# A change to a kernel

A Trainium2 kernel in raw Bass. Each change is traced through the code before it is run; then its result is given, and at the end why.

## The inputs

From the reference program:

~~~python
kernel_name = 'mk_perceiver_d2_seqx_r8_276f8c'
~~~

The reference program's inputs, by name, type and shape:

~~~text
x: float32 [8, 64, 512]
ctx_4096: float32 [8, 1601, 512]
L0_xattn_Wq: float32 [512, 4096]
L0_xattn_bq: float32 [4096]
L0_xattn_Wkv: float32 [512, 2048]
L0_xattn_bkv: float32 [2048]
L0_xattn_Wo: float32 [4096, 512]
L0_xattn_bo: float32 [512]
L0_attn_W_in: float32 [2048, 512]
L0_attn_conv_w: float32 [1024, 4]
L0_attn_conv_b: float32 [1024]
L0_attn_W_x: float32 [64, 1024]
L0_attn_W_dt: float32 [1024, 32]
L0_attn_b_dt: float32 [1024]
L0_attn_A_log: float32 [1024, 16]
L0_attn_D: float32 [1024]
L0_attn_W_out: float32 [512, 1024]
L0_ffn_weight: float32 [512, 512]
L0_ffn_bias: float32 [512]
L1_attn_wq: float32 [512, 512]
L1_attn_wk: float32 [512, 512]
L1_attn_wv: float32 [512, 512]
L1_attn_wo: float32 [512, 512]
L1_ffn_w_gate: float32 [8, 170, 64]
L1_ffn_w_up: float32 [8, 170, 64]
L1_ffn_w_down: float32 [8, 64, 170]
~~~

## The kernel

This version passes the check below. Parts that the changes do not touch are left out, as marked.

~~~python
from contextlib import ExitStack
import numpy as np
import concourse.bass as bass
from concourse import mybir
from concourse.alu_op_type import AluOpType as ALU
F32 = mybir.dt.float32
F32R = mybir.dt.float32r
ACT = mybir.ActivationFunctionType
AX_X = mybir.AxisListType.X
AX_XY = mybir.AxisListType.XY
P = 128
class Scope:
    def __init__(self, nc, name):
        self.nc, self.name, self.stack, self.sems = nc, name, ExitStack(), []
# ... lines 15 to 22 left out
    def sb(self, name, shape, dt=F32):
        return self.stack.enter_context(self.nc.sbuf_tensor(f"{self.name}_{name}", shape, dt))
    def ps(self, name, shape):
        return self.stack.enter_context(self.nc.psum_tensor(f"{self.name}_{name}", shape, F32))
    def sem(self, name):
        self.sems.append(self.nc.alloc_semaphore(f"{self.name}_{name}"))
        return self.sems[-1]
# ... lines 30 to 33 left out
def product(nc, out, left, right, first, last):
    nc.tensor.matmul(out, left[0], right[0], start=first, stop=False)
    nc.tensor.matmul(out, left[0], right[1], start=False, stop=False)
    return nc.tensor.matmul(out, left[1], right[0], start=False, stop=last)
# ... lines 38 to 41 left out
class Context:
    def __init__(self, nc, scope, ctx_t):
        self.nc, self.ctx_t = nc, ctx_t
        _, _, KC, self.S = ctx_t.shape
        self.SE = self.S + self.S % 2
        self.TILES = even_tiles(self.SE)
        self.raw = scope.sb("raw", [P, 2, KC, self.TILES[0][1]])
        self.hi, self.lo = scope.sb("hi", [P, KC, self.SE], F32R), scope.sb("lo", [P, KC, self.SE], F32R)
        self.loaded = [scope.sem(f"loaded{t}") for t in range(len(self.TILES))]
        self.pad_set, self.hi_set, self.lo_set = (scope.sem(n) for n in ("pad_set", "hi_set", "lo_set"))
    def parts(self, t):
        c, w = self.TILES[t]
        w = min(w, self.S - c)
        return self.raw[:, t % 2, :, 0:w], self.hi[:, :, c:c + w], self.lo[:, :, c:c + w]
    def load(self, sp, b, t):
        c, w = self.TILES[t]
        w = min(w, self.S - c)
        sp.dma_start(self.raw[:, t % 2, :, 0:w], self.ctx_t[b][:, :, c:c + w]).then_inc(self.loaded[t], 16)
    def split_first(self, pool):
        for part in (self.hi, self.lo):
            self.nc.gpsimd.memset(part[:, :, self.S:self.SE].bitcast(F32), 0.0).then_inc(self.pad_set, 1)
        pool.wait_ge(self.pad_set, 2)
        for t in range(len(self.TILES)):
            pool.wait_ge(self.loaded[t], 16)
            src, hi, lo = self.parts(t)
            self.nc.gpsimd.tensor_scalar(hi, src, 1.0, 1.0, ALU.mult, ALU.mult).then_inc(self.hi_set, 1)
# ... lines 68 to 76 stand in the diff
        self.wv_hi, self.wv_lo = scope.sb("wv_hi", [P, KC, 2 * D], F32R), scope.sb("wv_lo", [P, KC, 2 * D], F32R)
        self.wk_in = [scope.sem(f"wk_in{i}") for i in range(2)]
# ... lines 79 to 88 stand in the diff
                      ).then_inc(self.wk_split, 1)
        pool.wait_ge(self.wv_in, 16)
        split_on_pool(self.nc, pool, self.wv_hi[:, :, :], self.wv_lo[:, :, :], self.wv_raw[:, :, :], self.hi_set, 2
                      ).then_inc(self.wv_split, 1)
        pool.wait_ge(self.wk_in[1], 16)
        split_on_pool(self.nc, pool, self.wk_hi[:, 1], self.wk_lo[:, 1], self.wk_raw[:, 1], self.hi_set, 3
                      ).then_inc(self.wk_split, 1)
class OutputInputs:
    def __init__(self, scope, context, early, o_dram, wo):
        B, _, _, GL = o_dram.shape
        G, H = wo.shape[2:]
        self.o_dram, self.wo = o_dram, wo
        space = context.raw[:, :, :, :].rearrange("p s k c -> p (s k c)")
        self.o_raw = space[:, 0:B * GL].rearrange("p (b n) -> p b n", b=B)
        self.w_raw = [space[:, B * GL:B * GL + 2 * H].rearrange("p (g n) -> p g n", g=2),
                      early.wv_raw[:, :, :].rearrange("p k n -> p (k n)").rearrange("p (g n) -> p g n", g=2)]
        self.arrived = scope.sem("arrived")
    def load(self, sp, j):
# ... lines 107 to 113 stand in the diff
    NQ = q_dram.shape[3]
    NU = NQ // P
    SE, TILES = context.SE, context.TILES
    NC = -(-S // P)
    NG = -(-NC // 2)
    NT = len(TILES)
    SCALE = float(D) ** -0.5
    PIECES = [(0, 2), (2, 4), (4, 6), (6, NG)]
# ... lines 122 to 125 left out
    KV_TILES = NKV * NT + NKV // 2 * NG
    def key_at(j):
        return j // 2 * (2 * NT + NG) + j % 2 * NT
    def value_at(j):
        return key_at(j - j % 2) + 2 * NT
# ... lines 131 to 138 left out
            group(B - 1, j, True)
        tail(B - 1)
    def has_keys(j, last):
        return not (last and j == NKV - 1)
    with Scope(nc, "xa") as sc:
# ... lines 144 to 150 stand in the diff
        st = sc.sb("st", [P, 2, NG, NQ, 2])
        pt_hi, pt_lo = sc.sb("pt_hi", [P, NC, NQ], F32R), sc.sb("pt_lo", [P, NC, NQ], F32R)
        mx, sums = sc.sb("mx", [P, 2, NQ]), sc.sb("sums", [P, 2, NQ])
        sum_hi, sum_lo = sc.sb("sum_hi", [P, NQ], F32R), sc.sb("sum_lo", [P, NQ], F32R)
        nmx = sc.sb("nmx", [P, NU])
# ... lines 156 to 174 stand in the diff
        sub_set, exp_set, hi_set, sum_part, sum_set, lo_set, lo_dve = (
            sc.sem(n) for n in ("sub_set", "exp_set", "hi_set", "sum_part", "sum_set", "lo_set", "lo_dve"))
        sum_hi_set, sum_lo_set = sc.sem("sum_hi_set"), sc.sem("sum_lo_set")
        o_full, sum_full, rden_set, on_set, o_free = (
            sc.sem(n) for n in ("o_full", "sum_full", "rden_set", "on_set", "o_free"))
        o_out = [sc.sem(f"o_out{i}") for i in range(2)]
        block = sc.block()
        def scored(j, p):
            a, z = PIECES[p]
            if z < NG:
                return st[:, j % 2, a:z, :, :]
            return st[0:rows(NC - 1), j % 2, a:z, :, 0:1]
        def by_chunk(t, p):
            a, z = PIECES[p]
            if z < NG:
                return t[:, 2 * a:2 * z, :].rearrange("p (g c) q -> p g c q", c=2)
            return t[0:rows(NC - 1), NC - 1:NC, :].unsqueeze(2)
        def d_ps(j, alone=False):
            if alone:
# ... lines 194 to 200 left out
        def _(sp):
            def weights(b, j):
                sp.wait_ge(wk_split, unit(b, j) - 1)
                sp.dma_start(wk_raw[:, j % 2], wk[j % NKV]).then_inc(wk_in[j % 2], 16)
                sp.wait_ge(q_split, unit(b, j) - 1)
                sp.dma_start(q_raw[:, j % 2], q_dram[b + j // NKV, j % NKV]).then_inc(q_in[j % 2], 16)
                if j % 2 == 0:
                    sp.wait_ge(wv_split, b * (NKV // 2) + j // 2)
                    sp.dma_start(wv_raw[:, :, :], wv[j % NKV // 2]).then_inc(wv_in, 16)
            def store(b, j):
                sp.wait_ge(o_free, unit(b, j) + 1)
                apart(sp, passed_sp)
                sp.dma_start(o_dram[b, j], o_sb[:, j % 2]).then_inc(o_out[j % 2], 16)
            def group(b, j, last):
                if not last or j + 2 < NKV:
                    weights(b, j + 2)
                if j == 2 and not last:
                    for t in range(2):
                        sp.wait_ge(ctx_lo_set, b * NT + NT - 1 + t)
                        context.load(sp, b + 1, t)
                store(b, j - 1)
                if j == NKV - 2 and not last:
                    for t in range(2, NT):
                        sp.wait_ge(ctx_lo_set, b * NT + NT + t - 1)
                        context.load(sp, b + 1, t)
                if j == NKV - 2 and last:
                    sp.wait_ge(o_out[0], (b * (NKV // 2) + j // 2 + 1) * 16)
                    sp.wait_ge(ctx_lo_set, B * NT)
# ... lines 229 to 240 stand in the diff
                sp.wait_ge(o_out[i], (B * NKV // 2 + 1) * 16)
        @block.gpsimd
        def _(pool):
            def halves(hi, lo, src, count):
                apart(pool, passed)
                nc.gpsimd.tensor_scalar(hi, src, 1.0, 1.0, ALU.mult, ALU.mult).then_inc(w_hi_set, 1)
                pool.wait_ge(w_hi_set, count)
                return nc.gpsimd.tensor_tensor(lo, src, hi.bitcast(F32), ALU.subtract)
            def count(b, j, kind):
                return b * (2 * NKV + NKV // 2) + j // 2 * 5 + j % 2 * 3 + kind + 1
            def key_weights(b, j):
                pool.wait_ge(wk_in[j % 2], (b * (NKV // 2) + j // 2 + 1) * 16)
                pool.wait_ge(kv_full, b * KV_TILES + key_at(j - 2) + NT)
                halves(wk_hi[:, j % 2], wk_lo[:, j % 2], wk_raw[:, j % 2], count(b, j, 0)).then_inc(wk_split, 1)
                pool.wait_ge(q_in[j % 2], (b * (NKV // 2) + j // 2 + 1) * 16)
                pool.wait_ge(s_full, unit(b, j - 1) * NG)
                halves(q_hi[:, j % 2], q_lo[:, j % 2], q_raw[:, j % 2], count(b, j, 1)).then_inc(q_split, 1)
            def value_weights(b, j):
                pool.wait_ge(wv_in, (b * (NKV // 2) + j // 2 + 1) * 16)
                pool.wait_ge(kv_full, b * KV_TILES + value_at(j - 2) + NG)
                halves(wv_hi[:, :, :], wv_lo[:, :, :], wv_raw[:, :, :], count(b, j, 2)).then_inc(wv_split, 1)
            def split_ctx(b, n):
                for t, (c, w) in enumerate(TILES):
                    pool.wait_ge(ctx_in[t], (n + 1) * 16)
                    used = min(NG, -(-(c + w) // (2 * P)))
                    pool.wait_ge(kv_full, b * KV_TILES + value_at(NKV - 2) + used)
                    apart(pool, passed)
                    raw, hi, lo = context.parts(t)
                    nc.gpsimd.tensor_scalar(hi, raw, 1.0, 1.0, ALU.mult, ALU.mult).then_inc(ctx_hi_set, 1)
                    pool.wait_ge(ctx_hi_set, n * NT + t + 1)
                    nc.gpsimd.tensor_tensor(lo, raw, hi.bitcast(F32), ALU.subtract).then_inc(ctx_lo_set, 1)
            def low(b, j, start=0):
                for p in range(start, NP):
                    pool.wait_ge(hi_set, unit(b, j) * NP + p + 1)
                    nc.gpsimd.tensor_tensor(by_chunk(pt_lo, p), scored(j, p).rearrange("p g q c -> p g c q"),
                                            by_chunk(pt_hi, p).bitcast(F32), ALU.subtract).then_inc(lo_set, 1)
            def sum_low(b, j):
                pool.wait_ge(sum_hi_set, unit(b, j) + 1)
                nc.gpsimd.tensor_tensor(sum_lo[:, :], sums[:, 1, :], sum_hi[:, :].bitcast(F32),
                                        ALU.subtract).then_inc(sum_lo_set, 1)
            def first():
                for i in range(2):
                    pool.wait_ge(q_in[i], 16)
                    halves(q_hi[:, i], q_lo[:, i], q_raw[:, i], 4 + i).then_inc(q_split, 1)
                nc.gpsimd.memset(ones_r[:, :].bitcast(F32), 1.0)
                nc.gpsimd.memset(st[:, :, NG - 1, :, :], 0.0).then_inc(ready, 1)
                group(0, 0, False)
            def group(b, j, last):
                if not last or j + 2 < NKV:
                    key_weights(b, j + 2)
                low(b, j, 1 if last and j == NKV - 1 else 0)
                sum_low(b, j)
                if j == NKV - 2 and not last:
# ... lines 294 to 298 left out
        def _(pe):
            def key_tile(b, j, t):
                c, w = TILES[t]
                n = key_at(j) + t
                if t == 0:
                    pe.wait_ge(wk_split, unit(b, j) + 1)
                if j % NKV == 0:
                    at = b + j // NKV
                    pe.wait_ge(ctx_lo_set, at * NT + t + 1)
                pe.wait_ge(kv_free, b * KV_TILES + n + 1)
# ... lines 309 to 312 left out
                end.then_inc(kv_full, 1)
            def value_tile(b, j, g):
                n = value_at(j) + g
                if g == 0:
                    pe.wait_ge(wv_split, b * (NKV // 2) + j // 2 + 1)
                pe.wait_ge(kv_free, b * KV_TILES + n + 1)
                for c in range(2 * g, min(2 * g + 2, NC)):
                    for kc in range(KC):
                        s = slice(c * P, c * P + rows(c))
                        o = (c % 2) * 2 * D
                        end = product(nc, kv_ps[0:rows(c), n % 2, o:o + 2 * D],
                                      (ctx_hi[:, kc, s], ctx_lo[:, kc, s]),
                                      (wv_hi[:, kc, :], wv_lo[:, kc, :]), kc == 0, kc == KC - 1)
                end.then_inc(kv_full, 1)
            def scores(b, j):
                pe.wait_ge(q_split, unit(b, j) + 1)
                seen = -1
                for g in range(NG):
                    pe.wait_ge(s_free, free_before(b, j, g))
                    for c in range(2 * g, min(2 * g + 2, NC)):
                        r = rows(c)
                        t = (c * P + r - 1) // TILES[0][1]
                        if t > seen:
                            pe.wait_ge(kv_free, b * KV_TILES + key_at(j) + t + 3)
# ... lines 337 to 354 left out
            def attend(b, j, between=None, alone=False):
                pe.wait_ge(on_set, unit(b, j) + 1)
                pe.wait_ge(kv_free, b * KV_TILES + value_at(j) + NG + 2)
                d = slice((j % 2) * D, (j % 2 + 1) * D)
                for p, (a, z) in enumerate(PIECES):
                    if between and p == NP - 1:
                        between()
                    if not alone:
                        pe.wait_ge(lo_set, unit(b, j) * NP + p + 1)
                    elif p == 0:
                        pe.wait_ge(lo_dve, 1)
                    else:
                        pe.wait_ge(lo_set, unit(b, j) * NP + p)
                    for c in range(2 * a, min(2 * z, NC)):
                        r = rows(c)
                        end = product(nc, o_ps[:, j % 2, 0:NQ], (v_hi[0:r, c, d], v_lo[0:r, c, d]),
                                      (pt_hi[0:r, c], pt_lo[0:r, c]), c == 0, c == NC - 1)
                    if alone and p == 1:
                        denominators(b, j, True).then_inc(sum_full, 1)
                if alone:
                    end.then_inc(o_full, 1)
# ... lines 376 to 382 stand in the diff
            def group(b, j, last, alone=False):
                scores(b, j)
                keys = list(range(NT)) if has_keys(j, last) else []
                if j % 2:
                    attend(b, j - 1, lambda: turn_maxima(b, j))
# ... lines 388 to 396 left out
                if j % 2 == 0:
                    if not alone:
                        attend(b, j - 1)
                    for g in range(NG):
                        value_tile(b, j, g)
            drive(pe, first, group, lambda b: attend(b, NKV - 1, alone=True))
        @block.scalar
        def _(act):
            def key_tile(b, j, t):
                c, w = TILES[t]
                n = key_at(j) + t
                act.wait_ge(kv_full, b * KV_TILES + n + 1)
                nc.scalar.activation(k_hi[:, c:c + w], kv_ps[:, n % 2, 0:w], ACT.Identity,
                                     bias=bk_sb[:, j % NKV:j % NKV + 1]).then_inc(kv_hi, 1)
            def value_tile(b, j, g):
                n = value_at(j) + g
                act.wait_ge(kv_full, b * KV_TILES + n + 1)
                m = min(2, NC - 2 * g)
                r = rows(2 * g)
                nc.scalar.activation(v_hi[0:r, 2 * g:2 * g + m, :],
                                     kv_ps[0:r, n % 2, 0:m * 2 * D].rearrange("p (c d) -> p c d", c=m),
                                     ACT.Copy).then_inc(kv_hi, 1)
            def copies(b, j, start, until):
                for g in range(start, until):
                    m = min(2, NC - 2 * g)
                    r = rows(2 * g)
                    act.wait_ge(s_full, unit(b, j) * NG + g + 1)
# ... lines 424 to 431 left out
            def exponential(b, j, p):
                t = scored(j, p)
                act.wait_ge(sub_set, unit(b, j) * NP + p + 1)
                nc.scalar.activation(t, t, ACT.Exp, scale=SCALE).then_inc(exp_set, 1)
            def high(b, j, p):
                act.wait_ge(exp_set, unit(b, j) * NP + p + 1)
                act.wait_ge(o_full, unit(b, j) + 1)
                nc.scalar.activation(by_chunk(pt_hi, p), scored(j, p).rearrange("p g q c -> p g c q"),
                                     ACT.Copy).then_inc(hi_set, 1)
            def sum_high(b, j):
                n = unit(b, j)
                act.wait_ge(sum_set, n + 1)
                if n > 0:
                    act.wait_ge(o_full, n + 1)
                nc.scalar.activation(sum_hi[:, :], sums[:, 1, :], ACT.Copy).then_inc(sum_hi_set, 1)
            def with_bias(b, j):
                act.wait_ge(on_set, unit(b, j) + 3)
                nc.scalar.activation(o_sb[:, j % 2], o_sb[:, j % 2], ACT.Identity,
                                     bias=bv_sb[:, j:j + 1]).then_inc(o_free, 1)
            def first():
                act.wait_ge(bias_in, 32)
# ... lines 453 to 458 stand in the diff
                    if not alone:
                        high(b, j - 1, 0)
                    copies(b, j, 3, NG)
                    if not alone:
                        sum_high(b, j - 1)
                        high(b, j - 1, 1)
                    key_tile(b, j + 1, 0)
                    if not alone:
                        high(b, j - 1, 2)
                    key_tile(b, j + 1, 1)
                    if not alone:
                        high(b, j - 1, 3)
# ... lines 471 to 483 stand in the diff
                        value_tile(b, j, g)
                        if g == 2:
                            sum_high(b, j)
                elif has_keys(j, last):
                    copies(b, j, 0, NG)
                    diagonal(b, j)
                    key_tile(b, j + 1, 0)
                    with_bias(b, j - 1)
                    exponential(b, j, 0)
                    key_tile(b, j + 1, 1)
                    exponential(b, j, 1)
                    key_tile(b, j + 1, 2)
                    exponential(b, j, 2)
                    exponential(b, j, 3)
                    key_tile(b, j + 1, 3)
                else:
                    copies(b, j, 0, NG)
                    diagonal(b, j)
                    for p in range(NP):
                        exponential(b, j, p)
# ... lines 504 to 509 left out
        def _(dve):
            def key_tile(b, j, t):
                c, w = TILES[t]
                n = key_at(j) + t
                dve.wait_ge(kv_hi, b * KV_TILES + n + 1)
                nc.vector.scalar_tensor_tensor(
                    out=k_lo[:, c:c + w], in0=kv_ps[:, n % 2, 0:w], scalar=bk_sb[:, j % NKV:j % NKV + 1],
                    in1=k_hi[:, c:c + w].bitcast(F32), op0=ALU.add, op1=ALU.subtract).then_inc(kv_free, 1)
            def value_tile(b, j, g):
                n = value_at(j) + g
                m = min(2, NC - 2 * g)
                r = rows(2 * g)
                dve.wait_ge(kv_hi, b * KV_TILES + n + 1)
                nc.vector.tensor_tensor(v_lo[0:r, 2 * g:2 * g + m, :],
                                        kv_ps[0:r, n % 2, 0:m * 2 * D].rearrange("p (c d) -> p c d", c=m),
                                        v_hi[0:r, 2 * g:2 * g + m, :].bitcast(F32),
                                        ALU.subtract).then_inc(kv_free, 1)
            def over_chunks(out, j, a, z, op):
                return nc.vector.tensor_reduce(out, st[:, j % 2, a:z, :, :].rearrange("p g q c -> p q g c"), AX_XY, op)
            def maxima(b, j, h):
                n = unit(b, j)
                first, r = m_ps[:, 1, :], rows(NC - 1)
                if h == 0:
                    dve.wait_ge(s_free, n * NG + 3 + NSLOT)
# ... lines 534 to 538 left out
                dve.wait_ge(s_free, n * NG + 6 + NSLOT)
                over_chunks(mx[:, 0, :], j, 3, 6, ALU.max).then_inc(mx_step, 1)
                dve.wait_ge(s_free, n * NG + NG + NSLOT)
                dve.wait_ge(mx_step, n * 3 + 1)
                nc.vector.tensor_tensor(first[0:r], first[0:r], st[0:r, j % 2, NG - 1, :, 0], ALU.max).then_inc(mx_step, 1)
# ... lines 544 to 555 left out
            def summed(b, j):
                dve.wait_ge(exp_set, unit(b, j) * NP + NP)
                dve.wait_ge(sum_lo_set, unit(b, j))
                over_chunks(sums[:, 1, :], j, 0, NG, ALU.add).then_inc(sum_set, 1)
# ... lines 560 to 576 left out
            def normalise(b, j, alone=False):
# ... lines 578 to 582 left out
                nc.vector.reciprocal(rden[:, :], d_ps(j, alone)).then_inc(rden_set, 1)
# ... lines 584 to 587 left out
                nc.vector.tensor_tensor(o_sb[:, j % 2], o_ps[:, j % 2, 0:NQ], rden[:, :], ALU.mult).then_inc(on_set, 1)
            def first():
                dve.sem_inc(kv_free, 2)
# ... lines 591 to 595 left out
                dve.wait_ge(bias_in, 32)
# ... lines 597 to 639 left out
class Chain:
    def __init__(self, eng, sem, start=0):
        self.eng, self.sem, self.count = eng, sem, start
# ... lines 643 to 646 left out
def layernorm_transposed(nc, name, x_sb, xt_hi, xt_lo, ident, load=None, prepare=None, arrival=None, first_weights=None,
                         eps=1e-5):
    _, RT, H = x_sb.shape
    KC = H // P
# ... lines 651 to 720 left out
class RowNorm:
    def __init__(self, nc, scope, x_sb, xt_hi, xt_lo, ident, place=None, slots=None, eps=1e-5):
        self.nc, self.x_sb, self.xt_hi, self.xt_lo, self.ident, self.place, self.eps = (
            nc, x_sb, xt_hi, xt_lo, ident, place, eps)
        _, RT, H = x_sb.shape
        self.RT, self.KC = RT, H // P
        self.slots = slots or RT
        self.xn = scope.sb("xn", [P, self.slots, H])
        self.stats, self.mv = scope.sb("stats", [P, RT, 6]), scope.sb("mv", [P, RT, 2])
        self.std, self.rstd = scope.sb("std", [P, RT]), scope.sb("rstd", [P, RT])
        self.eps_sb, self.root = scope.sb("eps", [P, 1]), scope.sb("root", [P, 1])
        self.eps_set, self.x_set, self.stats_set, self.var_set, self.std_set, self.rstd_set, self.xn_set, self.turned, \
            self.xt_hi_set, self.xt_lo_set = (
                scope.sem(n) for n in ("eps_set", "x_set", "stats_set", "var_set", "std_set", "rstd_set",
                                       "xn_set", "turned", "xt_hi_set", "xt_lo_set"))
# ... lines 736 to 765 left out
    def high(self, act, r):
        act.wait_ge(self.turned, r + 1)
        self.nc.scalar.activation(self.rows(self.xt_hi, r), self.bank(r), ACT.Copy).then_inc(self.xt_hi_set, 1)
# ... lines 769 to 774 left out
def split_on_pool(nc, pool, hi, lo, src, hi_set, count):
    nc.gpsimd.tensor_scalar(hi, src, 1.0, 1.0, ALU.mult, ALU.mult).then_inc(hi_set, 1)
    pool.wait_ge(hi_set, count)
    return nc.gpsimd.tensor_tensor(lo, src, hi.bitcast(F32), ALU.subtract)
class Arrival:
    def __init__(self, nc, scope, x, identity, x_sb, ident, ones):
        self.nc, self.x, self.identity, self.x_sb, self.ident, self.ones = nc, x, identity, x_sb, ident, ones
        self.RT = x_sb.shape[1]
        self.x_in, self.ident_in = [scope.sem(f"x_in{r}") for r in range(self.RT)], scope.sem("ident_in")
# ... lines 784 to 790 left out
class FirstWeights:
    def __init__(self, nc, scope, raw, hi, lo, arrived, hi_set, lo_set):
        self.nc, self.arrived, self.hi_set, self.lo_set = nc, arrived, hi_set, lo_set
        KC = raw.shape[1]
        self.parts = [tuple(t[:, h * KC // 2:(h + 1) * KC // 2] for t in (raw, hi, lo)) for h in range(2)]
        self.hi_half, self.lo_half = scope.sem("hi_half"), scope.sem("lo_half")
    def high(self, act):
        act.wait_ge(self.arrived, 16)
        for raw, hi, _ in self.parts:
            self.nc.scalar.activation(hi, raw, ACT.Copy).then_inc(self.hi_half, 1)
        act.sem_inc(self.hi_set, 1)
    def low_half(self, pool):
        raw, hi, lo = self.parts[0]
        pool.wait_ge(self.hi_half, 1)
        self.nc.gpsimd.tensor_tensor(lo, raw, hi.bitcast(F32), ALU.subtract).then_inc(self.lo_half, 1)
    def low_rest(self, dve):
        raw, hi, lo = self.parts[1]
        dve.wait_ge(self.hi_half, 2)
        dve.wait_ge(self.lo_half, 1)
        self.nc.vector.tensor_tensor(lo, raw, hi.bitcast(F32), ALU.subtract).then_inc(self.lo_set, 1)
def queries(nc, x_sb, ident, xt_hi, xt_lo, wq, bq, q_dram, context, early, arrival):
    NKV, _, KC, GD = wq.shape
    D = P
    G = GD // D
    B = q_dram.shape[0]
    R = xt_hi.shape[2]
    with Scope(nc, "q") as sc:
# ... lines 818 to 821 left out
        bias_in = sc.sem("bias_in")
# ... lines 823 to 825 left out
        q_out = early.q_out
        first_weights = FirstWeights(nc, sc, raw[:, 0], w_hi[:, 0], w_lo[:, 0], w_in[0], w_hi_set, w_lo_set)
        def load(sp):
# ... lines 829 to 831 left out
            sp.dma_start(bq_sb[:, :], bq).then_inc(bias_in, 16)
# ... lines 833 to 840 left out
        def _(sp):
# ... lines 842 to 847 left out
            for t in range(2, len(context.TILES)):
                sp.wait_ge(context.lo_set, t - 1)
                context.load(sp, 0, t)
            early.load(sp)
        def evacuate(act, j0, i):
            act.wait_ge(q_out[i], (j0 + 2) * 8)
# ... lines 854 to 859 left out
            act.dma_start(q_dram[:, j0 + i].rearrange("b d n -> d b n"),
                          q_sb[:, i].rearrange("p b g l -> p b (g l)")).then_inc(q_out[i], 16)
        @block.scalar
        def _(act):
            act.sem_inc(q_out[0], 16)
            act.sem_inc(q_out[1], 16)
            act.wait_ge(bias_in, 16)
# ... lines 867 to 888 left out
        def _(pe):
            pe.sem_inc(q_full, 2 * G)
            pe.sem_inc(q_set, G)
            with pe.Fori(0, NKV // 2) as h:
                j0 = 2 * h
                for i in range(2):
                    pe.wait_ge(w_lo_set, j0 + i + 1)
                    for g in range(G):
                        pe.wait_ge(q_set, (j0 + i) * G + g + 1)
                        for k in range(KC):
                            end = product(nc, q_ps[:, g, :],
# ... lines 900 to 905 stand in the diff
    L = GL // G
    RT = B * L // P
    with Scope(nc, "wo") as sc:
        o_raw = [early.o_raw, sc.sb("o_raw", [P, B, GL])[:, :, :]]
        w_raw = sc.sb("w_raw", [P, G, H])
# ... lines 911 to 913 left out
        ps = sc.ps("ps", [P, RT, 512])
        bias_in = sc.sem("bias_in")
        a_in, IN = [early.arrived, sc.sem("a_in1")], (48, 32)
        hi_set, lo_set, used, done, x_set = (sc.sem(n) for n in ("hi_set", "lo_set", "used", "done", "x_set"))
# ... lines 918 to 920 left out
        def weight(i, g):
            return w_raw[:, g] if i else early.w_raw[g // 2][:, g % 2]
# ... lines 923 to 925 left out
        def _(sp):
            sp.dma_start(bo_sb[:, :], bo.rearrange("(a n) -> a n", a=1).broadcast_to([P, H])).then_inc(bias_in, 16)
            def load(j):
                sp.dma_start(o_raw[1], o_dram[:, j].rearrange("b d n -> d b n")).then_inc(a_in[1], 16)
                sp.dma_start(w_raw[:, :, :], wo[j]).then_inc(a_in[1], 16)
            load(1)
            with sp.Fori(1, NKV // 2) as h:
                j0 = 2 * h
                sp.wait_ge(lo_set, (j0 + 1) * G)
                early.load(sp, j0)
                sp.wait_ge(lo_set, (j0 + 2) * G)
# ... lines 937 to 948 left out
        def _(dve):
            dve.sem_inc(lo_set, 2 * G)
            with dve.Fori(0, NKV // 2) as h:
                j0 = 2 * h
                for i in range(2):
                    for g in range(G):
# ... lines 955 to 957 left out
                        nc.vector.tensor_tensor(w_lo[:, i, g], weight(i, g), w_hi[:, i, g].bitcast(F32),
                                                ALU.subtract).then_inc(lo_set, 1)
            dve.wait_ge(bias_in, 16)
# ... lines 961 to 967 left out
        def _(pe):
            pe.sem_inc(used, 2)
            def pair(j0, first, last):
                for i in range(2):
                    for g in range(G):
                        pe.wait_ge(lo_set, (j0 + i + 2) * G + g + 1)
# ... lines 974 to 988 left out
    DC, _, _, KC, _ = w_in.shape
# ... lines 990 to 1126 left out
    _, RT, N = ssm_sb.shape
# ... lines 1128 to 1249 left out
def mamba_scan(nc, u_sb, gate_sb, b_all, c_diag, c_all, b_in, c_in, dt_sb, dtu, a_sb, dk, d_bu, h_c, w_out, wo_raw, ident):
# ... lines 1251 to 1253 left out
    DB, HN, B, L = d_bu.shape[1:]
    NH = NS // HN
# ... lines 1256 to 1265 left out
    with Scope(nc, "ms") as sc:
# ... lines 1267 to 1374 left out
        def _(pe):
# ... lines 1376 to 1388 left out
            def outputs(i):
# ... lines 1390 to 1412 left out
def mamba_output(nc, x_sb, y_sb, raw, following):
    DC, R = y_sb.shape[1:]
    H = raw.shape[2]
    RT = R // P
    with Scope(nc, "mo") as sc:
        w_hi, w_lo = sc.sb("w_hi", [P, DC, H], F32R), sc.sb("w_lo", [P, DC, H], F32R)
        y_hi, y_lo = sc.sb("y_hi", [P, DC, R], F32R), sc.sb("y_lo", [P, DC, R], F32R)
        ps = sc.ps("ps", [P, RT, 512])
        hi_set, lo_set, done = (sc.sem(n) for n in ("hi_set", "lo_set", "done"))
# ... lines 1422 to 1432 left out
        def _(dve):
            for c in range(DC):
                dve.wait_ge(hi_set, 2 * c + 2)
                nc.vector.tensor_tensor(y_lo[:, c, :], y_sb[:, c, :], y_hi[:, c, :].bitcast(F32), ALU.subtract)
                nc.vector.tensor_tensor(w_lo[:, c, :], raw[:, c, :], w_hi[:, c, :].bitcast(F32),
                                        ALU.subtract).then_inc(lo_set, 1)
# ... lines 1439 to 1443 left out
        def _(pe):
            for c in range(DC):
                pe.wait_ge(lo_set, c + 1)
# ... lines 1447 to 1452 left out
def mamba(nc, x_sb, ident, B, w_in, conv_w, conv_b, w_x, w_dt, b_dt, a_log, d_skip, w_out,
          following):
    RT = x_sb.shape[1]
    H = x_sb.shape[2]
# ... lines 1457 to 1483 left out
class TernaryWeights:
    def __init__(self, nc, scope, w, bias):
        self.nc, self.w, self.bias = nc, w, bias
        KC, H = w.shape[1:]
        self.tern_r = scope.sb("tern_r", [P, KC, H], F32R)
        self.tot, self.scale = scope.sb("tot", [P, 2]), scope.sb("scale", [P, 1])
        self.part, self.few = scope.sb("part", [P, 2]), scope.sb("few", [P, 1])
        self.w_in, self.own, self.part_set, self.tot_full = (
            scope.sem(n) for n in ("w_in", "own", "part_set", "tot_full"))
# ... lines 1493 to 1509 left out
    def totals(self, pe, bank, ones):
        pe.wait_ge(self.part_set, 1)
        self.nc.tensor.matmul(bank[:, 0:2], ones[:, :], self.part[:, :], start=True, stop=True).then_inc(self.tot_full, 1)
# ... lines 1513 to 1521 left out
def ternary_linear(nc, x_sb, xt_hi, xt_lo, weights, ones, load):
    KC, H = weights.w.shape[1:]
    R = xt_hi.shape[2]
    RT = R // P
    with Scope(nc, "tl") as sc:
        tot_ps = sc.ps("tot_ps", [P, 512])
        ps = sc.ps("ps", [P, RT, 512])
        bias_sb = sc.sb("bias", [P, H])
        bias_in, own, done = (sc.sem(n) for n in ("bias_in", "own", "done"))
        block = sc.block()
        @block.sync
        def _(sp):
            bias = weights.bias.rearrange("(a n) -> a n", a=1).broadcast_to([P, H])
            sp.dma_start(bias_sb[:, :], bias).then_inc(bias_in, 16)
            load(sp)
        @block.vector
        def _(dve):
            step = Chain(dve, own)
            weights.finish(dve, tot_ps, step)
            dve.wait_ge(bias_in, 16)
# ... lines 1542 to 1557 left out
class ContextRows:
    TURNED = 7
    def __init__(self, nc, scope, ctx, ctx_t):
        self.nc, self.ctx, self.ctx_t = nc, ctx, ctx_t
        _, self.S, H = ctx.shape
        KC = ctx_t.shape[2]
        self.NC = -(-self.S // P)
        self.GROUPS = [(0, 4), (4, self.TURNED), (self.TURNED, self.NC - 1), (self.NC - 1, self.NC)]
        self.TILES = [(c, min(w, self.S - c)) for c, w in even_tiles(self.S + self.S % 2)]
        self.front = scope.sb("front", [P, 2, 2, self.TURNED, H])
        self.back = scope.sb("back", [P, 2, self.NC - self.TURNED, H])
        self.turned = scope.sb("turned", [P, 2, KC, self.S])
        self.front_in = [[[scope.sem(f"front_in{i}_{b}_{g}") for g in range(2)] for b in range(2)] for i in range(2)]
        self.back_in = [[scope.sem(f"back_in{b}_{g}") for g in range(2)] for b in range(2)]
        self.turned_in = [scope.sem(f"turned_in{h}") for h in range(2)]
# ... lines 1573 to 1590 left out
    def load_turned(self, sp, r):
        ends = [self.TURNED * P, self.TILES[2][0] + self.TILES[2][1], self.S]
        for h in range(2):
            for b in range(2):
                sp.dma_start(self.turned[:, b, :, ends[h]:ends[h + 1]],
                             self.ctx_t[2 * r + b][:, :, ends[h]:ends[h + 1]]).then_inc(self.turned_in[h], 16)
# ... lines 1597 to 1601 left out
def context_attention(nc, x_sb, xt, context, ident, norm, load_next):
    S, NC, GROUPS, TILES, turned = context.S, context.NC, context.GROUPS, context.TILES, context.turned
    rows = context.rows
    H = x_sb.shape[2]
    KC, R = xt.shape[1:]
    RT = R // P
    L = P // 2
    NG = len(GROUPS)
    NT = len(TILES)
# ... lines 1611 to 1627 left out
    with Scope(nc, "ca") as sc:
# ... lines 1629 to 1654 left out
        def keep_probs(copy, eng, r, g):
# ... lines 1656 to 1658 left out
            if r > 0:
                eng.wait_ge(pv_done, r * NG)
            return copy(pt[0:n, a:z, :], s_ps[0:n, g, 0:(z - a) * P].rearrange("p (c q) -> p c q", q=P))
        @block.sync
        def _(sp):
            for g in range(2):
                context.load(sp, 1, g)
            for r in range(RT - 1):
                sp.wait_ge(s_full, (r + 1) * NT)
                context.load_turned(sp, r + 1)
                for g in range(NG):
                    to = r + 2 if g < 2 else r + 1
                    if to < RT:
                        sp.wait_ge(pv_done, r * NG + g + 1)
# ... lines 1673 to 1675 left out
        def _(pe):
# ... lines 1677 to 1703 left out
            def turn_probs(r):
                pe.wait_ge(exp_set, (r + 1) * NT)
# ... lines 1706 to 1710 left out
            def values(r, c):
# ... lines 1712 to 1719 left out
                for b in range(2):
                    if c == GROUPS[context.group_of(c)][0]:
                        context.wait(pe, r, b, context.group_of(c))
# ... lines 1723 to 1781 left out
        def _(dve):
            def maximum(r, t):
                dve.wait_ge(s_full, r * NT + t + 1)
                nc.vector.tensor_reduce(part[:, r % 2, t:t + 1], s_ps[:, t, 0:TILES[t][1]], AX_X,
                                        ALU.max).then_inc(part_set, 1)
            def largest(r):
                dve.wait_ge(part_set, (r + 1) * NT)
                if r >= 2:
                    dve.wait_ge(exp_set, (r - 1) * NT)
                nc.vector.tensor_reduce(nmax[:, r % 2, :], part[:, r % 2, :], AX_X, ALU.max, negate=True).then_inc(nmax_set, 1)
            def divisors(r):
                dve.wait_ge(exp_set, (r + 1) * NT)
# ... lines 1794 to 1796 left out
            def residual(r):
                dve.wait_ge(pv_done, (r + 1) * NG)
# ... lines 1799 to 1828 left out
class OctonionWeights:
    def __init__(self, nc, scope, given):
        self.nc, self.given = nc, given
        _, _, O = given["w_gate"].shape
        D8 = given["w_down"].shape[2]
        REST_CHUNKS = given["w_rest"].shape[1]
        KC = given["sign_in"].shape[1]
        self.O, self.D8, self.KC, self.MAIN = O, D8, KC, given["w_down"].shape[0]
        self.LEFT = O - self.MAIN
        self.PARTS = P // self.LEFT
        self.F = 8 * O
        self.FC = 8 + REST_CHUNKS
        self.WIDEST = max(self.F, REST_CHUNKS * 8 * D8)
        self.tern = [scope.sb(f"tern{i}", [P, KC * 8 * O], F32R) for i in range(2)]
        self.down, self.rest = scope.sb("down", [P, 8, D8]), scope.sb("rest", [P, REST_CHUNKS, 8, D8])
        self.sign_in, self.sign_down, self.sign_rest = (
            scope.sb("sign_in", [P, KC, 8]), scope.sb("sign_down", [P, 8, 8]), scope.sb("sign_rest", [P, REST_CHUNKS, 8]))
        self.part, self.tot = scope.sb("part", [P, 4]), scope.sb("tot", [P, 4])
        self.scale, self.half, self.nhalf = (scope.sb(n, [P, 3]) for n in ("scale", "half", "nhalf"))
        self.w_in = [scope.sem(f"w_in{i}") for i in range(4)]
        self.sign_in_set, self.zero_set, self.part_set, self.tot_full, self.own, self.own_up, \
            self.own_down, self.up_tern, self.gate_tern, self.late_set, self.left_set, self.down_tern, self.down_set = (
            scope.sem(n) for n in ("sign_in_set", "zero_set", "part_set", "tot_full", "own", "own_up",
                                 "own_down", "up_tern", "gate_tern", "late_set", "left_set", "down_tern", "down_set"))
# ... lines 1853 to 1889 left out
    def totals(self, pe, bank, ones):
        pe.wait_ge(self.part_set, 4)
        self.nc.tensor.matmul(bank[:, 0:4], ones[:, :], self.part[:, :], start=True, stop=True).then_inc(self.tot_full, 1)
# ... lines 1893 to 1926 left out
        for kc in range(self.KC):
# ... lines 1928 to 1930 left out
        for kc in range(self.KC):
# ... lines 1932 to 1935 left out
        for kc in range(self.KC):
# ... lines 1937 to 1946 left out
def self_attention(nc, x_sb, xt_hi, xt_lo, w_qkv, w_o, rotary, head_mask, causal, ident, ones, B, NH, weights, norm, raw,
                   raw_in):
    RT, H = x_sb.shape[1:]
    KC = H // P
# ... lines 1951 to 1957 left out
    with Scope(nc, "sa") as top:
# ... lines 1959 to 1961 left out
        with Scope(nc, "sa1") as sc:
# ... lines 1963 to 2031 left out
            def _(act):
                def high(i, k):
                    nc.scalar.activation(w_hi[:, i, k], raw[:, i % 2, k], ACT.Copy).then_inc(w_hi_set, 1)
# ... lines 2035 to 2101 left out
        with Scope(nc, "sa2") as sc:
# ... lines 2103 to 2202 left out
            def _(act):
                def high(r):
                    act.wait_ge(o_full, (r + 1) * KC)
                    nc.scalar.activation(ot_hi[:, :, rows_of(r)], o_ps[:, r % 2], ACT.Copy).then_inc(ot_hi_set, 1)
# ... lines 2207 to 2265 left out
            ps = sc.ps("ps", [P, RT, 512])
# ... lines 2267 to 2331 left out
def octonion_ffn(nc, x_sb, xt_hi, xt_lo, weights):
    RT, H = x_sb.shape[1:]
    KC, FC, width, scale = weights.KC, weights.FC, weights.width, weights.scale
    R = RT * P
    with Scope(nc, "fo") as sc:
# ... lines 2337 to 2341 left out
        ps = sc.ps("ps", [P, RT, 512])
# ... lines 2343 to 2383 left out
        def _(act):
            def high(c):
                w = width(c)
                act.wait_ge(u_read, c + 1)
                if c >= 2:
                    act.wait_ge(used, c - 1)
                nc.scalar.activation(h_hi[0:w, c % 2, :], h_sb[0:w, c % 2, :], ACT.Copy).then_inc(h_hi_set, 1)
# ... lines 2391 to 2451 left out
def perceiver(nc, x, ctx, ctx_t, identity, xa, ma, fl, sa, of, out):
    B = ctx.shape[0]
    _, RT, H = x.shape
    R = RT * P
    NKV = xa["wk"].shape[0]
    GL = xa["wq"].shape[3] * (R // B) // P
    q_dram = nc.dram_tensor("q_scratch", (B, NKV, P, GL), F32, kind="Internal").ap()
    o_dram = nc.dram_tensor("o_scratch", (B, NKV, P, GL), F32, kind="Internal").ap()
    with Scope(nc, "all") as sc:
        x_sb, ident, ones = sc.sb("x", [P, RT, H]), sc.sb("ident", [P, P]), sc.sb("ones", [P, P])
        x_out = sc.sem("x_out")
        arrival = Arrival(nc, sc, x, identity, x_sb, ident, ones)
        def normalised(name, stage, plain=True, load=None):
            with Scope(nc, name) as s:
                xt_hi, xt_lo = s.sb("xt_hi", [P, H // P, R], F32R), s.sb("xt_lo", [P, H // P, R], F32R)
                if plain:
# ... lines 2468 to 2479 stand in the diff
            mamba(nc, x_sb, ident, B, **ma, following=ternary)
            with Scope(nc, "n4") as s4:
                xt_hi, xt_lo = s4.sb("xt_hi", [P, H // P, R], F32R), s4.sb("xt_lo", [P, H // P, R], F32R)
                w_raw = s4.sb("w_raw", [P, 2, H // P, H])
                w_raw_in = [s4.sem(f"w_raw_in{i}") for i in range(2)]
                norm = RowNorm(nc, s4, x_sb, xt_hi, xt_lo, ident, slots=2)
                with Scope(nc, "n3") as s3:
                    rows = ContextRows(nc, s3, ctx, ctx_t)
# ... lines 2488 to 2495 left out
                    normalised("n2", lambda hi, lo: ternary_linear(nc, x_sb, hi, lo, ternary, ones, load((2, 3))),
# ... lines 2497 to 2508 left out
def kernel(**inputs):
# ... lines 2510 to 2514 left out
    def rows(w, shape=None):
# ... lines 2516 to 2518 left out
    B, L, H = i["x"].shape
    S = i["ctx_4096"].shape[1]
    NKV, D, NH = 8, 128, 32
# ... lines 2522 to 2577 left out
    alone = {
# ... lines 2579 to 2585 left out
    def given(name, a):
        arrays[f"in_{name}"] = a
        return nc.dram_tensor(f"in_{name}", a.shape, mybir.dt.from_np(a.dtype), kind="ExternalInput").ap()
# ... lines 2589 to 2594 left out
~~~

## The check

Each version is built for the chip and then run in the instruction-level simulator with its race detector on. The run must end, and the outputs must be finite and agree with the reference within bounds. A version can fail by a data race, a semaphore race, a deadlock, NaN or inf, wrong values, a read of memory that it has not written, or a refusal by the build. The simulator fills memory that was never written with NaN and refuses most reads of bytes that still belong to an earlier tile. The race detector takes semaphore waits and drains, with what follows from them, as order. Queue order serves between TensorE's matmuls and transposes, except in the row-tile case below; on another engine it does not order a compute instruction's write after an earlier compute instruction's read, whatever the distance. It also counts as data races, when nothing orders them, two engines on one PSUM bank and 32-partition quadrant, reads included; two matmuls from different row tiles of one tiling mode into one bank and quadrant; and two Pool instructions in which different Q7 cores both read or both write the same 16 partitions, the cores being counted from each operand's start partition. A wait on an engine's compute instruction covers its earlier compute instructions. Most reads of SBUF or PSUM bytes last written under another tensor's name are refused, padding included.

## Change 1, to the kernel above

~~~diff
--- before.py
+++ after.py
@@ -68,9 +68,12 @@
             pool.wait_ge(self.hi_set, t + 1)
             self.nc.gpsimd.tensor_tensor(lo, src, hi.bitcast(F32), ALU.subtract).then_inc(self.lo_set, 1)
 class EarlyWeights:
-    def __init__(self, nc, scope, wk, wv):
-        self.nc, self.wk, self.wv = nc, wk, wv
-        _, _, KC, D = wk.shape
+    def __init__(self, nc, scope, wk, wv, bk, bv, q_dram):
+        self.nc, self.wk, self.wv, self.bk, self.bv, self.q_dram = nc, wk, wv, bk, bv, q_dram
+        NKV, _, KC, D = wk.shape
+        self.bk_sb, self.bv_sb = scope.sb("bk_sb", [P, NKV]), scope.sb("bv_sb", [P, NKV])
+        self.q_raw = scope.sb("q_raw", [P, 2, q_dram.shape[3]])
+        self.kv_ps = scope.ps("kv_ps", [P, 2, 512])
         self.wk_raw = scope.sb("wk_raw", [P, 2, KC, D])
         self.wk_hi, self.wk_lo = scope.sb("wk_hi", [P, 2, KC, D], F32R), scope.sb("wk_lo", [P, 2, KC, D], F32R)
         self.wv_raw = scope.sb("wv_raw", [P, KC, 2 * D])
@@ -79,10 +82,27 @@
         self.wv_in, self.hi_set, self.wk_split, self.wv_split = (
             scope.sem(n) for n in ("wv_in", "w_hi_set", "wk_split", "wv_split"))
         self.q_out = [scope.sem(f"q_out{i}") for i in range(2)]
+        self.q_in = [scope.sem(f"q_in{i}") for i in range(2)]
+        self.bias_in, self.kv_full = scope.sem("bias_in"), scope.sem("kv_full")
     def load(self, sp):
         sp.dma_start(self.wk_raw[:, 0], self.wk[0]).then_inc(self.wk_in[0], 16)
         sp.dma_start(self.wv_raw[:, :, :], self.wv[0]).then_inc(self.wv_in, 16)
         sp.dma_start(self.wk_raw[:, 1], self.wk[1]).then_inc(self.wk_in[1], 16)
+        sp.dma_start(self.bk_sb[:, :], self.bk).then_inc(self.bias_in, 16)
+        sp.dma_start(self.bv_sb[:, :], self.bv).then_inc(self.bias_in, 16)
+        for i in range(2):
+            sp.wait_ge(self.q_out[i], 32)
+            sp.dma_start(self.q_raw[:, i], self.q_dram[0, i]).then_inc(self.q_in[i], 16)
+    def first_key_tile(self, pe, context, t):
+        c, w = context.TILES[t]
+        if t == 0:
+            pe.wait_ge(self.wk_split, 1)
+        pe.wait_ge(context.lo_set, t + 1)
+        KC = self.wk_hi.shape[2]
+        for kc in range(KC):
+            end = product(self.nc, self.kv_ps[:, t, 0:w], (self.wk_hi[:, 0, kc], self.wk_lo[:, 0, kc]),
+                          (context.hi[:, kc, c:c + w], context.lo[:, kc, c:c + w]), kc == 0, kc == KC - 1)
+        end.then_inc(self.kv_full, 1)
     def split(self, pool):
         pool.wait_ge(self.wk_in[0], 16)
         split_on_pool(self.nc, pool, self.wk_hi[:, 0], self.wk_lo[:, 0], self.wk_raw[:, 0], self.hi_set, 1
@@ -107,7 +127,7 @@
         sp.dma_start(self.o_raw, self.o_dram[:, j].rearrange("b d n -> d b n")).then_inc(self.arrived, 16)
         for h in range(2):
             sp.dma_start(self.w_raw[h], self.wo[j][:, 2 * h:2 * h + 2]).then_inc(self.arrived, 16)
-def cross_attention(nc, context, early, following, wk, wv, bk, bv, ident, ones, q_dram, o_dram):
+def cross_attention(nc, context, early, following, wk, wv, ident, q_dram, o_dram):
     B, _, KC, S = context.ctx_t.shape
     NKV = wk.shape[0]
     D = wk.shape[3]
@@ -144,7 +164,7 @@
         ctx_hi, ctx_lo = context.hi, context.lo
         wk_raw, wk_hi, wk_lo = early.wk_raw, early.wk_hi, early.wk_lo
         wv_raw, wv_hi, wv_lo = early.wv_raw, early.wv_hi, early.wv_lo
-        q_raw = sc.sb("q_raw", [P, 2, NQ])
+        q_raw = early.q_raw
         q_hi, q_lo = sc.sb("q_hi", [P, 2, NQ], F32R), sc.sb("q_lo", [P, 2, NQ], F32R)
         k_hi, k_lo = sc.sb("k_hi", [P, SE], F32R), sc.sb("k_lo", [P, SE], F32R)
         v_hi, v_lo = sc.sb("v_hi", [P, NC, 2 * D], F32R), sc.sb("v_lo", [P, NC, 2 * D], F32R)
@@ -156,19 +176,19 @@
         diag, ones_r = sc.sb("diag", [P, NQ], F32R), sc.sb("ones_r", [P, P], F32R)
         rden = sc.sb("rden", [P, NQ])
         o_sb = sc.sb("o_sb", [P, 2, NQ])
-        bk_sb, bv_sb = sc.sb("bk_sb", [P, NKV]), sc.sb("bv_sb", [P, NKV])
-        kv_ps = sc.ps("kv_ps", [P, 2, 512])
+        bk_sb, bv_sb = early.bk_sb, early.bv_sb
+        kv_ps = early.kv_ps
         s_ps = sc.ps("s_ps", [P, NSLOT, 512])
         m_ps = sc.ps("m_ps", [P, 2, NQ])
         o_ps = sc.ps("o_ps", [P, 2, 512])
-        bias_in = sc.sem("bias_in")
+        bias_in = early.bias_in
         ctx_in, ctx_hi_set, ctx_lo_set = context.loaded, context.hi_set, context.lo_set
         wk_in, wv_in = early.wk_in, early.wv_in
-        q_in = [sc.sem(f"q_in{i}") for i in range(2)]
+        q_in = early.q_in
         passed, passed_sp = sc.sem("passed"), sc.sem("passed_sp")
         w_hi_set, wk_split, wv_split = early.hi_set, early.wk_split, early.wv_split
         ready, q_split = sc.sem("ready"), sc.sem("q_split")
-        kv_full, kv_hi, kv_free = sc.sem("kv_full"), sc.sem("kv_hi"), sc.sem("kv_free")
+        kv_full, kv_hi, kv_free = early.kv_full, sc.sem("kv_hi"), sc.sem("kv_free")
         s_full, s_free = sc.sem("s_full"), sc.sem("s_free")
         mx_step, mx_set, mt_full, nmx_set, diag_set, bm_full = (
             sc.sem(n) for n in ("mx_step", "mx_set", "mt_full", "nmx_set", "diag_set", "bm_full"))
@@ -229,12 +249,8 @@
                     sp.wait_ge(wv_split, B * NKV // 2)
                     following.load(sp, 0)
             def first():
-                sp.dma_start(bk_sb[:, :], bk).then_inc(bias_in, 16)
-                sp.dma_start(bv_sb[:, :], bv).then_inc(bias_in, 16)
                 for i in range(2):
                     sp.wait_ge(early.q_out[i], (NKV // 2 + 1) * 16)
-                for i in range(2):
-                    sp.dma_start(q_raw[:, i], q_dram[0, i]).then_inc(q_in[i], 16)
                 weights(0, 2)
             drive(sp, first, group, lambda b: store(b, NKV - 1))
             for i in range(2):
@@ -376,7 +392,7 @@
                 else:
                     denominators(b, j).then_inc(o_full, 1)
             def first():
-                for t in range(NT):
+                for t in range(2, NT):
                     key_tile(0, 0, t)
                 pe.wait_ge(ready, 1)
                 group(0, 0, False, True)
@@ -453,6 +469,21 @@
                 for t in range(NT):
                     key_tile(0, 0, t)
                 group(0, 0, False, True)
+            def first_unit(b, j):
+                exponential(b, j, 0)
+                exponential(b, j, 1)
+                value_tile(b, j, 0)
+                exponential(b, j, 2)
+                exponential(b, j, 3)
+                high(b, j, 0)
+                value_tile(b, j, 1)
+                high(b, j, 1)
+                high(b, j, 2)
+                value_tile(b, j, 2)
+                high(b, j, 3)
+                sum_high(b, j)
+                for g in range(3, NG):
+                    value_tile(b, j, g)
             def group(b, j, last, alone=False):
                 if j % 2 == 0:
                     copies(b, j, 0, 3)
@@ -471,13 +502,15 @@
                     key_tile(b, j + 1, 2)
                     diagonal(b, j)
                     key_tile(b, j + 1, 3)
+                    if alone:
+                        first_unit(b, j)
+                        return
                     for p in range(NP):
                         exponential(b, j, p)
                     high(b, j, 0)
                     high(b, j, 1)
                     value_tile(b, j, 0)
-                    if not alone:
-                        with_bias(b, j - 1)
+                    with_bias(b, j - 1)
                     high(b, j, 2)
                     high(b, j, 3)
                     for g in range(1, NG):
@@ -900,6 +933,8 @@
                                           (w_hi[:, i, k, g * D:(g + 1) * D], w_lo[:, i, k, g * D:(g + 1) * D]),
                                           (xt_hi[:, k, :], xt_lo[:, k, :]), k == 0, k == KC - 1)
                         end.then_inc(q_full, 1)
+            for t in range(2):
+                early.first_key_tile(pe, context, t)
 def attention_output(nc, x_sb, early, o_dram, wo, bo):
     B, NKV, D, GL = o_dram.shape
     G, H = wo.shape[2:]
@@ -2468,12 +2503,12 @@
                     layernorm_transposed(nc, f"{name}_ln", x_sb, xt_hi, xt_lo, ident, load)
                 stage(xt_hi, xt_lo)
         with Scope(nc, "ctx") as s:
-            context, early = Context(nc, s, ctx_t), EarlyWeights(nc, s, xa["wk"], xa["wv"])
+            context, early = Context(nc, s, ctx_t), EarlyWeights(nc, s, xa["wk"], xa["wv"], xa["bk"], xa["bv"], q_dram)
             outputs = OutputInputs(s, context, early, o_dram, xa["wo"])
             normalised("n0", lambda hi, lo: queries(nc, x_sb, ident, hi, lo, xa["wq"], xa["bq"], q_dram, context, early,
                                                     arrival),
                        False)
-            cross_attention(nc, context, early, outputs, xa["wk"], xa["wv"], xa["bk"], xa["bv"], ident, ones, q_dram, o_dram)
+            cross_attention(nc, context, early, outputs, xa["wk"], xa["wv"], ident, q_dram, o_dram)
             attention_output(nc, x_sb, outputs, o_dram, xa["wo"], xa["bo"])
         with Scope(nc, "fl") as s:
             ternary = TernaryWeights(nc, s, fl["w"], fl["bias"])
~~~

### Trace

1. The diff, hunk by hunk.
 - `EarlyWeights.__init__` takes `bk, bv, q_dram` and now owns `bk_sb`, `bv_sb`, `q_raw`, `kv_ps`, `q_in`, `bias_in` and `kv_full`.
 - `load` gains two bias DMAs, and two `q_raw` DMAs behind `q_out[i] >= 32`.
 - `first_key_tile` is new PE code writing `kv_ps[:, t, 0:w]`.
 - `cross_attention` drops `bk, bv, ones` and aliases the moved tiles and semaphores.
 - SP `first()` loses the bias and q loads; PE `first()` starts at t=2.
 - ACT gets `first_unit` for the `alone` unit, and `with_bias` loses its guard.
 - The PE block of `queries` ends with two `first_key_tile` calls; the call sites in `perceiver` follow.

2. Space. `PIECES` ends `(6, NG)` with one chunk in the last group, so NG is 7 and NC 13; the ACT and DVE code uses key tiles 0 to 3, so NT=4. In the cross phase the moved buffers only change owner, so the sum there does not grow. In `queries` and `attention_output` the growth is `q_raw` plus two `[P, NKV]` tiles, about 2 KiB if NQ is 256, with no total printable.
 PSUM grows by two banks in `queries`. `q_ps[:, g, :]` is written whole by a moving operand of width R, so its rows are R wide; for R=256 and G=4 that is two banks. With `kv_ps` that makes four of eight. The layer norm's banks are in left-out lines and cannot be added. `attention_output` holds RT banks plus these two. No overflow is shown.

3. Do the moved q reads see written DRAM? ACT does `act.sem_inc(q_out[0], 16)`, then `evacuate` waits `(j0 + 2) * 8`: 16 at j0=0, 32 at j0=2, 64 at j0=6. Each store adds 16, so at most one store per i is in flight. `q_out[i] >= 32` therefore needs the 16 from `sem_inc` and all 16 of the j0=0 store. That store wrote `q_dram[:, i]`; the load reads `q_dram[0, i]`. Later stores write rows 2 and up, disjoint. The Trainium skill's DMA page says only the full 16 means the data landed, and warns about two DMAs sharing a semaphore; here the next store is issued only after 32, so no partial counts mix.

4. Can the SP wait block something it must still load? `early.load(sp)` is the last call in SP's `queries` block, after the context loop. Inside it the wk, wv and bias DMAs precede the q waits. Nothing later in SP feeds ACT's first store, so the wait ends.

5. `q_in`: `first()` on Pool waits `q_in[i] >= 16`, given by the early loads. `weights(0, 2)` writes `q_raw[:, 0]` after `q_split >= 1`, and Pool waits 32 for j=2: `(0 + 1 + 1) * 16`. Counts agree. SP still waits `q_out[i] >= 80` before `weights(0, 2)`, so reads of rows 2 and 3 follow all stores.

6. `bias_in`: both bias DMAs add 16 and the two readers wait for 32, the total. The name inside `queries`, `bias_in = sc.sem("bias_in")`, belongs to another scope. Every byte of `bk_sb` and `bv_sb` is loaded under the early name before use.

7. `first_key_tile`, t=0: PE waits `wk_split >= 1` and `lo_set >= 1`. `wk_split` comes from the Pool subtract that follows the `hi_set` wait, covering `wk_hi[:, 0]` and `wk_lo[:, 0]`. `lo_set` is incremented per tile by Pool's subtract, itself after the high half. t=1 waits 2. Tiles 0 and 1 do not touch the pad column. The group starts at kc==0 and its bank holds nothing else: `kv_ps[:, t]` is one 2 KiB bank per t. Start clears that bank only, as the PSUM page of the Trainium skill gives it.
 Could PE block for ever here? Pool needs the context loads and `wk_in[0]`; SP issues them with waits on `lo_set` up to NT-2. PE's own loop is already complete, so no cycle is seen.

8. The handover. `kv_full` reaches 2 in `queries`. In the cross block PE begins at n=2 and waits `kv_free >= 3`; DVE's `sem_inc(kv_free, 2)` plus the evacuation of tile 0 gives 3. ACT waits `kv_full >= 1` for n=0, already true, and its read of the bank is ordered by that wait. n=3 needs 4, so tile 1 evacuated. PE's skipped `wk_split` wait for t=2 is covered by PE having waited earlier. Pool's `key_weights(0, 2)` waits `key_at(0) + NT` = 4, unchanged.

9. `first_unit`: is there a cycle from the new ACT order? Tiles: keys of j=1 are n=4..7, values n=8..14. `value_tile(0)` on ACT waits `kv_full >= 9`; PE needs `kv_free >= 9`, so tile 6 evacuated. ACT has done key tiles 2 and 3 of j+1 before. DVE would hold tile 6 if it sat behind a wait for the later exponentials, such as `summed`, which waits all four; its order is in left-out lines. ACT's old order needed subtractions before value tiles as well.
 `value_tile(1)`, n=9, needs tile 7, evacuated likewise. `value_tile(2)`, n=10, needs DVE's value tile 0, whose ACT half has run; all four exponentials are done by then, so `summed` cannot stand in the way. `high(3)` after it feeds Pool's `low`, and no printed DVE wait there is on `hi_set`.
 `sum_high` still comes after value tile 2 and before value tile 3, as in the old loop's `if g == 2`. The left-out DVE order could only matter between tile 6 and `exponential(2)`.

10. Are counts kept? `exp_set` rises 0..3 in p order, `hi_set` likewise, `kv_hi` in n order 8..14, `sum_hi_set` once: all waits keyed by index still name the right instruction. The highs wait `exp_set >= p+1` and `o_full >= 1`, as before. Seven value tiles are emitted: 0, 1, 2, then 3 to 6. `return` skips only the rest of the even branch, whose printed tail is those same steps. `with_bias` was skipped for `alone`; the non-alone calls are unchanged.

11. Dropped names: `bk`, `bv` were used by the removed DMAs. `ones` does not appear in printed `cross_attention` lines, which use `ones_r`; left-out lines could not be checked.

12. Weighing. No printed line gives a race, a bad count or an unwritten read. The riskiest new access is PE's early write of `kv_ps` before the cross block, closed by its own banks and by `kv_free >= n + 1` from n=2. Residual doubt rests on left-out PSUM sizes and DVE order. The forecast is a pass.

Verdict before the run: it passes the check (chance of passing: 77 in 100).

### Result

The version failed with a data race.

~~~text
RaceCondition: Single-core race (core 0)
WRITE(xa_st) without proper synchronization with prior op READ(q_q_sb) that updates ctx_q_out0 to 80, but this WRITE only waited on ctx_q_out0 >= 64. The prior op is SDMA packets on HWDGE queue of Activation (qActDynamicHW) engines 0,1,2,3,4,5,6,7,8,9,10,11,12,13,14,15 (#6 on engine 0).
Prior Instruction I-414 : ACT DMACopy wait:S[q_q_set]>=32 out=[dt.float32@q_scratch_set+196608:[[256, 128], [262144, 8], [1, 256]]] in=[dt.float32@q_q_sb_set:[[4096, 128], [256, 8], [1, 256]]] queue=qActDynamicHW mode=Copy oob_is_err=True cce_op=AluOpType.bypass single_packet=False ant_dge_precooked=True  update:S[ctx_q_out0]+=16
Current Instruction I-1230 :  PL Memset out=[dt.float32@xa_st_set+3072:[[7168, 128], [3584, 2], [1, 512]]] mode=Const constant=0  update:S[xa_ready]++1
~~~

## Trying a fix

The Pool memset of `st` (I-1230) writes bytes that a store out of `q_sb` (I-414, on the Activation queue) may still be reading. That store raises `q_out[0]` to 80; Pool's order reaches only 64, as `evacuate` waits `(j0 + 2) * 8`, 64 at j0=6, before the last store. Formerly SP waited 80 for both i before issuing the loads that raise `q_in`, so Pool's `pool.wait_ge(q_in[i], 16)` also proved the stores done. The change issues those loads in `load` after `q_out[i] >= 32`, and SP's retained waits for 80 order nothing on Pool before `ready`. Pool must itself have both final counts before its first write in this scope; at the top of its `first()` this also covers `q_hi` and everything following `q_split` or `ready`, while the loads stay early.

~~~diff
--- before.py
+++ after.py
@@ -296,4 +296,6 @@
                                         ALU.subtract).then_inc(sum_lo_set, 1)
             def first():
+                for i in range(2):
+                    pool.wait_ge(early.q_out[i], (NKV // 2 + 1) * 16)
                 for i in range(2):
                     pool.wait_ge(q_in[i], 16)
~~~

With NKV=8 the new waits ask for 80, the initial 16 plus four stores of 16 for each i, so they end without help from Pool. They restore on Pool the order that SP's load issue used to carry, and `copies` follows through `q_split` and `s_full`. No space or count changes. The remaining risk is a second fault: DVE order in left-out lines, or early ACT and DVE writes over `q_sb` after the layout moved by `q_raw`. Chance of passing: 84 in 100.

The patched version passed the check.

The pass confirms that Pool's missing order after the final count was the fault. The message names `q_out[0]` alone, and the run does not show whether the wait on `q_out[1]` is needed as well. The patched version was not run on a chip. The patch cures it but adds more order than the message needs: "before its first write in this scope" asks for more than the message shows to be needed, since it names only `st`, and Pool writes `q_hi` and `q_lo` earlier in `first()`. Both `halves` calls now wait too, which gives up their overlap with the last stores, while the `q_raw` loads stay early.

## Why change 1 failed

The rule comes from the message and the Trainium skill's DMA page: only a full completion count, not a partial one, shows that a DMA is done, so a compute instruction's write over the source buffer of a store on the Activation queue must be ordered after a full count that shows the store's reads done, by the writer's own wait or by one it inherits. Before the change the place of SP's `q_raw` loads, behind its waits for 80, protected Pool's memset through `q_in`. The message names no other order, so on a chip zeros could reach `q_scratch`; whether timing spares it was not run.

The trace in hindsight. Step 5 is true as written but stopped short: "SP still waits `q_out[i] >= 80` before `weights(0, 2)`, so reads of rows 2 and 3 follow all stores." It checked the DRAM rows and not what else the wait did. Step 3 likewise treated the stores only as writers of `q_dram`, never as readers of `q_sb`. No step asked what Pool had learned through the old `q_in`, or which new tiles reuse the `q` scope's SBUF. The removed loads, their place behind the wait, and the printed waits of Pool's `first()`, on `q_in` and on Pool's own `w_hi_set`, showed the lost edge. That `st` lies over the old `q_sb` is known from the message, since the allocations of the `q` scope are left out. Step 12's "No printed line gives a race, a bad count or an unwritten read" was therefore false, and the riskiest access it named, PE's early write of `kv_ps`, was not the one that failed.

Step 2 also miscounted. The message gives 8 × 256 = 2048 fp32 per partition for one `q_sb` slot, so `q_ps` with G × R = 2048 takes four banks, not two; with `kv_ps` that is six of eight. This did not matter to the result, and the patched version passed with it.

To carry over. When a load is moved before a wait on earlier DMA stores, find every engine that got its order with those stores through the load's semaphore, and check its writes, and those of engines ordered through it, into memory that the stores' source buffer has given up.
